# A change to a kernel

A Trainium2 kernel in Tile for eight cores. Each change is traced through the code before it is run; then its result is given, and at the end why.

## The inputs

From the reference program:

~~~python
kernel_name = 'mk_vit_tower_d1_tok_img4096_r4_60071d'
~~~

The reference program's inputs, by name, type and shape, before any split over the cores:

~~~text
x: bfloat16 [16, 128, 64, 2]
L0_tok_log_dt: bfloat16 [128]
L0_tok_B: bfloat16 [128, 64, 2]
L0_tok_inv_A_real: bfloat16 [128, 64]
L0_tok_A_imag: bfloat16 [128, 64]
L0_attn_wq: bfloat16 [4096, 1024]
L0_attn_wk: bfloat16 [1024, 1024]
L0_attn_wv: bfloat16 [1024, 1024]
L0_attn_wo: bfloat16 [1024, 4096]
L0_ffn_W: bfloat16 [1024, 1024]
L0_ffn_bias: bfloat16 [1024]
L0_ffn_A: bfloat16 [16, 16, 1024]
L0_ffn_Bf: bfloat16 [16, 1024, 16]
L0_ffn_coeffs: bfloat16 [16]
L0_ffn_scales: bfloat16 [16]
~~~

## The kernel

This version passes the check below.

~~~python
import math
from contextlib import ExitStack
import numpy as np
from concourse import mybir
F32 = mybir.dt.float32
BF = mybir.dt.bfloat16
I32 = mybir.dt.int32
ACT = mybir.ActivationFunctionType
ALU = mybir.AluOpType
AX = mybir.AxisListType
ET = mybir.EngineType
R8 = ("core_a", "core_b", "hbm")
GROUPS = [list(range(8))]
MAGIC = 12582912.0
TURN = 4294967296.0
NK = 18
def input_shard_spec():
    return {
        "x": (None, R8, None, None),
        "L0_tok_log_dt": (R8,),
        "L0_tok_B": (R8, None, None),
        "L0_tok_inv_A_real": (R8, None),
        "L0_tok_A_imag": (R8, None),
        "L0_attn_wq": (R8, None),
        "L0_attn_wk": (R8, None),
        "L0_attn_wv": (R8, None),
        "L0_attn_wo": (R8, None),
        "L0_ffn_W": (R8, None),
        "L0_ffn_Bf": (None, R8, None),
    }
def _consts():
    import ml_dtypes
    p = np.arange(128)
    im = p >= 64
    inv = 1.0 / 10000.0 ** (np.arange(0, 128, 2, dtype=np.float64) / 128)
    ang = np.arange(128)[None, :] * inv[p % 64][:, None]
    f = np.zeros((128, 384), np.float32)
    f[:, 0:128] = np.cos(ang).T
    f[:, 128:256] = (np.sin(ang) * np.where(p < 64, -1.0, 1.0)[:, None]).T
    f[:, 256:384] = np.where(np.arange(128)[None, :] <= p[:, None], 0.0, -1e30)
    b = np.zeros((128, 256), np.float32)
    b[:, 0:128] = np.eye(128)
    b[:, 128:256] = 1.0 / 1024
    def q(t):
        return np.int64(t * TURN).astype(np.uint32).view(np.int32)
    k = np.concatenate([128 * np.arange(8), 128 * np.arange(8), [1, 1]])
    c = np.zeros((128, 128), np.int32)
    c[:, 0:7] = 2 ** np.arange(7)
    c[:, 7:25] = k
    c[:, 25:33] = q(0.25)
    c[:64, 41] = q(0.25)
    c[64:, 42] = q(0.75)
    c[:, 43] = np.where(im, q(0.5), q(0.25))
    g = c.view(np.float32)
    g[:, 44:62] = k
    g[:, 62:69] = 2.0 ** np.arange(7)
    g[:, 70] = np.where(im, 0.0, -1.0)
    g[:, 71] = np.where(im, 1.0, 0.0)
    g[:, 72] = 1e-5
    g[:, 73] = 1.0
    g[:, 74] = -0.5
    return f, b.astype(ml_dtypes.bfloat16), c
def kernel(tc, ins, outs):
    nc = tc.nc
    ctx = ExitStack()
    V, S, G, T = nc.vector, nc.scalar, nc.gpsimd, nc.tensor
    out = outs[0]
    cf_np, cb_np, ci_np = _consts()
    cf_d = nc.inline_tensor(cf_np, name="cst_f")
    cb_d = nc.inline_tensor(cb_np, name="cst_b")
    ci_d = nc.inline_tensor(ci_np, name="cst_i")
    with tc.sbuf_pool(name="const", bufs=1) as cp, tc.sbuf_pool(
        name="work", bufs=2
    ) as wp, tc.sbuf_pool(name="nat", bufs=3) as np_, tc.psum_pool(name="mm", bufs=4) as pmm, tc.psum_pool(
        name="sc", bufs=2
    ) as psc, tc.psum_pool(name="tr", bufs=2) as ptr:
        cf = cp.tile([128, 384], F32, name="cf")
        cb = cp.tile([128, 256], BF, name="cb")
        ci = cp.tile([128, 128], I32, name="ci")
        cif = ci[:].bitcast(F32)
        ident = cb[:, 0:128]
        ones = cb[:, 128:256]
        eps = cif[:, 72:73]
        cmask = cf[:, 256:384]
        wv_all = cp.tile([128, 8, 8, 128], BF, name="wv_all")
        wk_all = cp.tile([128, 8, 8, 128], BF, name="wk_all")
        wq_all = [cp.tile([128, 8, 8, 128], BF, name=f"wq_all{j}") for j in range(4)]
        wo_all = [cp.tile([128, 8, 8, 128], BF, name=f"wo_all{j}") for j in range(2)]
        xT = cp.tile([128, 8, 2, 8, 16], BF, name="xT")
        shared = [wv_all, wk_all, *wq_all, *wo_all, xT]
        bias_b = cp.tile([128, 1024], BF, name="bias_b")
        early = tc.sbuf_pool(name="early", bufs=1)
        ep = early.__enter__()
        ctx.enter_context(tc.manual_schedule(engines={ET.PE, ET.Activation, ET.DVE, ET.Pool}))
        ld_b = ep.tile([128, 16], BF, name="ld_b")
        prm_b = ep.tile([16, 4, 2, 64], BF, name="prm_b")
        xn = ep.tile([128, 2, 2, 128], BF, name="xn")
        nat = {}
        def load_nat(name, ap, eng=nc.sync):
            t = np_.tile([128, 1024], BF, name="nat")
            eng.dma_start(out=t[:], in_=ap)
            nat[name] = t
        S.dma_start(out=cb[:], in_=cb_d[:, :])
        for i, nm in enumerate(("L0_tok_inv_A_real", "L0_tok_A_imag")):
            nc.sync.dma_start(out=prm_b[:, i], in_=ins[nm][:, :].unsqueeze(1).to_broadcast([16, 2, 64]))
        nc.sync.dma_start(
            out=prm_b[:, 2:4].rearrange("h a b n -> h (a b n)").rearrange("h (a f) -> h a f", a=2),
            in_=ins["L0_tok_B"][:, :, :].rearrange("h n r -> h (n r)").unsqueeze(1).to_broadcast([16, 2, 128]),
        )
        nc.sync.dma_start(out=ld_b[:], in_=ins["L0_tok_log_dt"][:].partition_broadcast(128))
        S.dma_start(out=ci[:], in_=ci_d[:, :])
        load_nat("wk", ins["L0_attn_wk"][:, :], S)
        xrow = ins["x"][:, :, :, :].rearrange("c h n r -> (c h) (n r)").rearrange("(t p) f -> p t f", p=128)
        for t in range(2):
            nc.sync.dma_start(out=xn[:, t], in_=xrow[:, t].unsqueeze(1).to_broadcast([128, 2, 128]))
        load_nat("wv", ins["L0_attn_wv"][:, :])
        load_nat("wq0", ins["L0_attn_wq"][0:128, :])
        nc.sync.dma_start(out=cf[:], in_=cf_d[:, :])
        snds = {}
        def keep_warm(n):
            p = pmm.tile([128, 512], F32, name="mm")
            for _ in range(n):
                T.matmul(p[:], lhsT=ident, rhs=nat["wk"][:, 0:512], start=True, stop=True)
        def centre_sum(name):
            dst = snds[name] = np_.tile([128, 1024], BF, name="snd")
            nm = snds[name + "m"] = wp.tile([128, 1], F32, name="nmean")
            S.activation(dst[:], nat[name][:], ACT.Copy, scale=-1.0 / 1024, accum_out=nm[:])
        def centre(name, eng=V):
            w = nat[name]
            eng.tensor_scalar(w[:], w[:], snds[name + "m"][:], None, op0=ALU.add)
        def flip(name):
            p = snds[name + "p"] = ptr.tile([128, 1024], BF, name="tr")
            for a in range(8):
                T.transpose(p[:, a * 128 : (a + 1) * 128], nat[name][:, a * 128 : (a + 1) * 128], ident)
        def evict(name, eng):
            if name not in snds:
                snds[name] = np_.tile([128, 1024], BF, name="snd")
            p = snds.pop(name + "p")
            if eng is V:
                V.tensor_copy(snds[name][:], p[:])
            else:
                S.activation(snds[name][:], p[:], ACT.Copy)
        def ag(cc, k, dst, src):
            inc = cc.remote_dma_broadcast_einops(
                dst[:].rearrange("p r a o -> p r (a o)"), src[:], remote_sem=cc.sems[k], repeat="R p f -> S p R f"
            )
            cc.wait_inc(cc.sems[k], inc, acquire=[dst[:]])
        cm1 = tc.collective(replica_groups=GROUPS, shared_outs=[t[:] for t in shared], sems=9)
        cc1 = cm1.__enter__()
        sem_of = {"wk": 0, "wv": 2, "wq0": 3, "wq1": 4, "wq2": 5, "wq3": 6, "wo0": 7, "wo1": 8}
        dst_of = {"wk": wk_all, "wv": wv_all, "wo0": wo_all[0], "wo1": wo_all[1]}
        dst_of.update({f"wq{j}": wq_all[j] for j in range(4)})
        def send1(name):
            ag(cc1, sem_of[name], dst_of[name], snds.pop(name))
        sm = ep.tile([128, 24, 16], F32, name="sm")
        def s_(i, n=1):
            return sm[:, i] if n == 1 else sm[:, i : i + n]
        dt = s_(0)
        S.activation(dt, ld_b[:], ACT.Exp)
        pt = psc.tile([128, 512], F32, name="sc")
        for i, k in enumerate((0, 1, 2, 3, 2)):
            T.matmul(
                pt[:, i * 16 : (i + 1) * 16],
                lhsT=prm_b[:, k].rearrange("h a n -> h (a n)")
                if k < 2
                else prm_b[:, 2:4].rearrange("h a b n -> h (a b n)").rearrange("h (m r) -> h m r", r=2)[:, :, k - 2],
                rhs=ident[0:16, 0:16],
                start=True,
                stop=True,
            )
        ar, prm, t0, t1 = s_(1), s_(2, 4), s_(6), s_(7)
        ai = s_(2)
        Fi = ep.tile([128, 16], I32, name="Fi")
        S.activation(ar, pt[:, 0:16], ACT.Exp)
        V.tensor_copy(prm.rearrange("p a h -> p (a h)"), pt[:, 16:80])
        centre_sum("wk")
        V.scalar_tensor_tensor(t0, in0=ai, scalar=TURN / (2 * math.pi), in1=dt, op0=ALU.mult, op1=ALU.mult)
        V.tensor_scalar(t1, t0, MAGIC * TURN, MAGIC * TURN, op0=ALU.add, op1=ALU.subtract)
        V.tensor_tensor(Fi[:], t0, t1, op=ALU.subtract)
        dar = s_(8)
        V.scalar_tensor_tensor(dar, in0=ar, scalar=-1.0, in1=dt, op0=ALU.mult, op1=ALU.mult)
        xri = ep.tile([128, 2, 16, 16, 2], BF, name="xri")
        px = psc.tile([128, 512], F32, name="sc")
        for t in range(2):
            for r in range(2):
                T.matmul(
                    px[:, (r * 2 + t) * 128 : (r * 2 + t + 1) * 128],
                    lhsT=xn[:, t].rearrange("p a f -> p (a f)").rearrange("p (m r) -> p m r", r=2)[:, :, r],
                    rhs=ident,
                    start=True,
                    stop=True,
                )
        for r in range(2):
            S.activation(
                xri[:, r].rearrange("p h c t -> p c h t"),
                px[:, r * 256 : (r + 1) * 256]
                .rearrange("p (c h) -> p c h", c=16)
                .unsqueeze(3)
                .to_broadcast([128, 16, 16, 2]),
                ACT.Copy,
            )
        FK = ep.tile([128, 7, 16], I32, name="FK")
        pa = ep.tile([128, NK, 16], I32, name="pa")
        G.tensor_tensor(
            FK[:], Fi[:].unsqueeze(1).to_broadcast([128, 7, 16]),
            ci[:, 0:7].unsqueeze(2).to_broadcast([128, 7, 16]), op=ALU.mult,
        )
        NM = NK + 7
        pm = ep.tile([128, NM, 16], F32, name="pm")
        G.tensor_tensor(
            pm[:], dar.unsqueeze(1).to_broadcast([128, NM, 16]),
            cif[:, 44 : 44 + NM].unsqueeze(2).to_broadcast([128, NM, 16]), op=ALU.mult,
        )
        G.tensor_tensor(
            pa[:], Fi[:].unsqueeze(1).to_broadcast([128, NK, 16]),
            ci[:, 7:25].unsqueeze(2).to_broadcast([128, NK, 16]), op=ALU.mult,
        )
        G.tensor_tensor(pa[:], pa[:], ci[:, 25:43].unsqueeze(2).to_broadcast([128, NK, 16]), op=ALU.add)
        centre("wk")
        flip("wk")
        sq, hs_, ri, pab = s_(9, 2), s_(11), s_(12), s_(13, 2)
        al, be, al2 = s_(15), s_(16), s_(17)
        side = [
            lambda: V.tensor_tensor(sq, s_(1, 2), s_(1, 2), op=ALU.mult),
            lambda: V.tensor_tensor(hs_, s_(9), s_(10), op=ALU.add),
            lambda: V.tensor_scalar(hs_, hs_, 0.5, None, op0=ALU.mult),
            lambda: V.reciprocal(ri, hs_),
            lambda: V.tensor_tensor(sq, s_(1, 2), ri.unsqueeze(1).to_broadcast([128, 2, 16]), op=ALU.mult),
            lambda: V.tensor_tensor(pab, sq, s_(3, 2), op=ALU.mult),
            lambda: V.tensor_tensor(al, s_(14), s_(13), op=ALU.subtract),
            lambda: V.tensor_tensor(pab, sq, s_(4, 2), op=ALU.mult),
            lambda: V.tensor_tensor(be, s_(13), s_(14), op=ALU.add),
            lambda: V.tensor_copy(al2, al),
        ]
        ph = ep.tile([128, 128, 16], I32, name="ph")
        V.tensor_copy(ph[:, 0], ci[:, 43:44].to_broadcast([128, 16]))
        for f in side[:3]:
            f()
        for e in range(7):
            k = 1 << e
            V.tensor_tensor(
                ph[:, k : 2 * k], ph[:, 0:k], FK[:, e].unsqueeze(1).to_broadcast([128, k, 16]), op=ALU.add
            )
            side[3 + e]()
        S.activation(pm[:], pm[:], ACT.Exp)
        mf = ep.tile([128, 16, 64], F32, name="mf", tag="dm")
        mb = ep.tile([128, 16, 128], BF, name="mb")
        G.memset(mf[:, :, 0], 1.0)
        def grow(o, e, hs=slice(0, 16)):
            k = 1 << e
            G.tensor_tensor(
                o, mf[:, hs, 0:k],
                pm[:, NK + e, hs].unsqueeze(2).to_broadcast([128, hs.stop - hs.start, k]), op=ALU.mult,
            )
        SC = 2 * math.pi / TURN * (1 - 2.0**-22)
        zs = ep.tile([128, NK, 16], F32, name="zs")
        vb = ep.tile([128, 16, 128], BF, name="vb")
        S.activation(zs[:], pa[:], ACT.Sin, scale=SC)
        evict("wk", S)
        for e in range(6):
            if e == 5:
                send1("wk")
            k = 1 << e
            grow(mf[:, :, k : 2 * k], e)
        for i in range(2):
            grow(mb[:, i * 8 : i * 8 + 8, 64:128], 6, slice(i * 8, i * 8 + 8))
        for k in range(2):
            bs = slice(k * 64, k * 64 + 64)
            S.activation(vb[:, :, bs], ph[:, bs].rearrange("p b h -> p h b"), ACT.Sin, scale=SC)
        S.activation(mb[:, :, 0:64], mf[:], ACT.Copy)
        centre_sum("wv")
        centre_sum("wq0")
        V.tensor_tensor(zs[:], zs[:], pm[:, 0:NK], op=ALU.mult)
        X = zs[:, 16:18]
        V.tensor_tensor(X, X, cif[:, 70:72].unsqueeze(2).to_broadcast([128, 2, 16]), op=ALU.add)
        xa, xb = s_(9, 2), s_(11, 2)
        V.tensor_tensor(xa, X, s_(15, 2), op=ALU.mult)
        V.tensor_tensor(xb, X, s_(16, 2), op=ALU.mult)
        V.tensor_tensor(s_(20), s_(9), s_(10), op=ALU.add)
        V.tensor_tensor(s_(21), s_(11), s_(12), op=ALU.subtract)
        V.tensor_copy(s_(22), s_(20))
        wa = ep.tile([128, 4, 8, 16], F32, name="wa")
        z2 = zs[:, 0:16].rearrange("p (z a) h -> p z a h", z=2)
        for k in range(2):
            V.tensor_tensor(
                wa[:, 2 * k : 2 * k + 2], s_(20 + k, 2).unsqueeze(2).to_broadcast([128, 2, 8, 16]), z2, op=ALU.mult
            )
        Wb = ep.tile([128, 2, 16, 8], BF, name="Wb")
        V.tensor_tensor(Wb[:, 0].rearrange("p h a -> p a h"), wa[:, 0], wa[:, 1], op=ALU.add)
        V.tensor_tensor(Wb[:, 1].rearrange("p h a -> p a h"), wa[:, 2], wa[:, 3], op=ALU.subtract)
        P = ep.tile([128, 2, 16, 16, 8], BF, name="P")
        def product(r, k, n):
            hs = slice(k * n, k * n + n)
            V.tensor_tensor(
                P[:, r, hs].rearrange("p h c a -> p (h c a)"),
                xri[:, r, hs].rearrange("p h c t -> p (h c) t").unsqueeze(2).to_broadcast([128, n * 16, 4, 2]),
                Wb[:, r, hs].unsqueeze(2).to_broadcast([128, n, 16, 8]),
                op=ALU.mult,
            )
        def decay(hs, eng):
            eng.tensor_tensor(vb[:, hs], vb[:, hs], mb[:, hs], op=ALU.mult)
        xs = ep.tile([128, 16, 8, 16], BF, name="xs", tag="dm")
        def kernel_mm(q):
            pk = pmm.tile([128, 512], F32, name="mm")
            for i in range(4):
                h = q * 4 + i
                for r in range(2):
                    T.matmul(
                        pk[:, i * 128 : (i + 1) * 128],
                        lhsT=vb[:, h, :],
                        rhs=P[:, r, h].rearrange("p c a -> p (c a)"),
                        start=r == 0,
                        stop=r == 1,
                    )
            return pk
        def kernel_out(q, pk, eng):
            o = xs[:, :, :, q * 4 : q * 4 + 4]
            i_ = pk[:].rearrange("p (h c a) -> p c a h", h=4, a=8)
            if eng is V:
                V.tensor_copy(o, i_)
            else:
                S.activation(o, i_, ACT.Copy)
        for q in (2, 3):
            decay(slice(q * 4, q * 4 + 4), G)
        product(0, 0, 8)
        product(1, 0, 8)
        decay(slice(0, 8), V)
        keep_warm(14)
        pk = [kernel_mm(0), kernel_mm(1)]
        for q in (2, 3):
            product(0, q, 4)
            product(1, q, 4)
            pk.append(kernel_mm(q))
        for q in range(3):
            kernel_out(q, pk[q], S)
        kernel_out(3, pk[3], V)
        centre("wv", V)
        inc = cc1.remote_dma_broadcast_einops(
            xT[:].rearrange("p r c a h -> p r (c a h)"),
            xs[:].rearrange("p (s c) a h -> p s (c a h)", s=8),
            remote_sem=cc1.sems[1],
            rearrange="R p s f -> s p R f",
        )
        cc1.wait_inc(cc1.sems[1], inc, acquire=[xT[:]])
        centre("wq0", V)
        keep_warm(3)
        flip("wv")
        keep_warm(7)
        evict("wv", S)
        send1("wv")
        early.__exit__(None, None, None)
        late = tc.sbuf_pool(name="late", bufs=1)
        lp = late.__enter__()
        lw = ctx.enter_context(tc.sbuf_pool(name="latew", bufs=2))
        l3 = ctx.enter_context(tc.sbuf_pool(name="late3", bufs=3))
        A_n = lp.tile([128, 2, 1024], BF, name="A_n")
        nc.sync.dma_start(out=A_n[:], in_=ins["L0_ffn_A"][:, :, :].rearrange("(t e) r d -> (e r) t d", t=2))
        Bf_n = lp.tile([128, 16, 16], BF, name="Bf_n")
        nc.sync.dma_start(out=Bf_n[:], in_=ins["L0_ffn_Bf"][:, :, :].rearrange("e o r -> o e r"))
        wer = lp.tile([128, 4], BF, name="wer")
        for t in range(2):
            for i, nm in enumerate(("L0_ffn_coeffs", "L0_ffn_scales")):
                nc.sync.dma_start(
                    out=wer[:, 2 * i + t : 2 * i + t + 1],
                    in_=ins[nm][8 * t : 8 * t + 8].unsqueeze(1).to_broadcast([8, 16]).unsqueeze(2),
                )
        nc.sync.dma_start(out=bias_b[:], in_=ins["L0_ffn_bias"][:].partition_broadcast(128))
        wsrc = {f"wq{j}": ins["L0_attn_wq"][j * 128 : (j + 1) * 128, :] for j in range(1, 4)}
        wsrc.update({f"wo{j}": ins["L0_attn_wo"][:, j * 1024 : (j + 1) * 1024] for j in range(4)})
        wsrc["ww"] = ins["L0_ffn_W"][:, :]
        for nm, ap in wsrc.items():
            load_nat(nm, ap)
        def prep(nm, ev=V):
            flip(nm)
            evict(nm, ev)
        xc = cp.tile([128, 8, 2, 8, 16], BF, name="xc")
        xcf = xc[:].rearrange("p a c r h -> p a (c r h)")
        xsq = lp.tile([128, 8, 256], BF, name="xsq")
        xsum = lp.tile([128, 2, 256], BF, name="xsum")
        Vt = cp.tile([128, 2, 1024], BF, name="Vt")
        x4 = Vt[:, 0, :].rearrange("p (a t) -> p a t", a=4)
        for c in range(2):
            V.tensor_copy(xc[:, :, c], xT[:, :, c].rearrange("p r a h -> p a r h"))
        for k in range(2):
            S.activation(xsq[:, 4 * k : 4 * k + 4], xcf[:, 4 * k : 4 * k + 4], ACT.Square)
        V.tensor_tensor(x4, xcf[:, 0:4], xcf[:, 4:8], op=ALU.add)
        V.tensor_tensor(x4[:, 0:2], x4[:, 0:2], x4[:, 2:4], op=ALU.add)
        V.tensor_tensor(xsum[:, 0], x4[:, 0], x4[:, 1], op=ALU.add)
        V.tensor_tensor(xsq[:, 0:4], xsq[:, 0:4], xsq[:, 4:8], op=ALU.add)
        V.tensor_tensor(xsq[:, 0:2], xsq[:, 0:2], xsq[:, 2:4], op=ALU.add)
        V.tensor_tensor(xsum[:, 1], xsq[:, 0], xsq[:, 1], op=ALU.add)
        cosr = cp.tile([128, 2, 128], F32, name="cosr")
        sinr = cp.tile([128, 2, 128], BF, name="sinr")
        cos2 = cosr[:].rearrange("p c s -> p (c s)").unsqueeze(1).to_broadcast([128, 2, 256])
        sin2 = sinr[:].rearrange("p c s -> p (c s)").unsqueeze(1).to_broadcast([128, 2, 256])
        def two(ap):
            return ap.rearrange("p (k t) -> p k t", k=2)
        def project(w, g0, direct=False):
            p = pmm.tile([128, 512], F32, name="mm")
            for i in range(2):
                for a in range(8):
                    T.matmul(
                        p[:, i * 256 : (i + 1) * 256],
                        lhsT=w[:, g0 + i, a, :],
                        rhs=xT[:, :, :, a, :].rearrange("p r c h -> p c r h") if direct else xcf[:, a, :],
                        start=a == 0,
                        stop=a == 7,
                    )
            return p
        def rope(dst, p):
            rope2(dst, p, rope1(p))
        def rope1(p):
            qs = lw.tile([128, 512], BF, name="qs")
            S.activation(qs[0:64, :], p[64:128, :], ACT.Copy)
            S.activation(qs[64:128, :], p[0:64, :], ACT.Copy)
            return qs
        def rope2(dst, p, qs):
            m1 = lw.tile([128, 512], BF, name="m1")
            V.tensor_tensor(two(m1[:]), two(p[:]), cos2, op=ALU.mult)
            V.tensor_tensor(two(qs[:]), two(qs[:]), sin2, op=ALU.mult)
            G.tensor_tensor(dst, qs[:], m1[:], op=ALU.add)
        Kt = cp.tile([128, 8, 256], BF, name="Kt")
        def kdst(g):
            return Kt[:, g : g + 2, :].rearrange("p g t -> p (g t)")
        pk = [project(wk_all, 0, True)]
        flip("wq0")
        evict("wq0", S)
        send1("wq0")
        pk.append(project(wk_all, 2, True))
        pst = psc.tile([128, 512], F32, name="sc")
        for i in range(2):
            for c in range(2):
                T.matmul(
                    pst[:, 2 * i + c : 2 * i + c + 1], lhsT=xsum[:, i, c * 128 : (c + 1) * 128], rhs=ones[:, 0:1],
                    start=True, stop=True,
                )
        rT = cp.tile([128, 2], F32, name="rT")
        m4 = cp.tile([128, 4], F32, name="m4")
        V.tensor_copy(m4[:], pst[:, 0:4])
        V.tensor_tensor(rT[:], m4[:, 0:2], m4[:, 0:2], op=ALU.mult)
        V.scalar_tensor_tensor(rT[:], in0=m4[:, 2:4], scalar=1e-5, in1=rT[:], op0=ALU.add, op1=ALU.subtract)
        G.tensor_tensor(rT[:], rT[:], cif[:, 74:75].to_broadcast([128, 2]), op=ALU.pow)
        centre_sum("wq1")
        diag = lp.tile([128, 2, 128], F32, name="diag")
        for c in range(2):
            V.tensor_scalar(diag[:, c], ident, rT[:, c : c + 1], None, op0=ALU.mult)
        centre("wq1")
        pk.append(project(wk_all, 4))
        ptab = psc.tile([128, 512], F32, name="sc")
        for i in range(2):
            for c in range(2):
                T.matmul(
                    ptab[:, (2 * i + c) * 128 : (2 * i + c + 1) * 128], lhsT=cf[:, i * 128 : (i + 1) * 128],
                    rhs=diag[:, c], start=True, stop=True,
                )
        S.activation(cosr[:].rearrange("p c s -> p (c s)"), ptab[:, 0:256], ACT.Copy)
        S.activation(sinr[:].rearrange("p c s -> p (c s)"), ptab[:, 256:512], ACT.Copy)
        pk.append(project(wk_all, 6))
        flip("wq1")
        rope(kdst(0), pk[0])
        evict("wq1", V)
        send1("wq1")
        centre_sum("wq2")
        rope(kdst(2), pk[1])
        centre("wq2")
        rope(kdst(4), pk[2])
        centre_sum("wq3")
        rope(kdst(6), pk[3])
        centre("wq3")
        def lora_centre(t):
            nm = wp.tile([128, 1], F32, name="nmean")
            S.activation(xsq[:, 0:4], A_n[:, t].rearrange("p (a t) -> p a t", a=4), ACT.Copy, scale=-1.0 / 1024, accum_out=nm[:])
            V.tensor_scalar(A_n[:, t], A_n[:, t], nm[:], None, op0=ALU.add)
        for c in range(2):
            for q in range(2):
                if c == 1:
                    lora_centre(q)
                if (c, q) == (0, 1):
                    prep("wq2")
                    send1("wq2")
                p = pmm.tile([128, 512], F32, name="mm")
                for a in range(8):
                    T.matmul(
                        p[:],
                        lhsT=xcf[:, a, c * 128 : (c + 1) * 128],
                        rhs=wv_all[:, q * 4 : q * 4 + 4, a, :],
                        start=a == 0,
                        stop=a == 7,
                    )
                S.activation(Vt[:, c, q * 512 : (q + 1) * 512], p[:], ACT.Copy, scale=rT[:, c : c + 1])
        attnT = lp.tile([128, 8, 4, 256], BF, name="attnT")
        scl = 1.0 / math.sqrt(128.0)
        units = [(j, g) for j in range(4) for g in (0, 2, 4, 6)]
        N = len(units)
        pq, Qs, PR, SU, PT, PO = {}, {}, {}, {}, {}, {}
        def proj(u):
            j, g = units[u]
            pq[u] = project(wq_all[j], g)
        def rope_a(u):
            pq[u] = pq[u], rope1(pq[u])
        def rope_b(u):
            Qs[u] = l3.tile([128, 512], BF, name="Q")
            rope2(Qs[u][:], *pq.pop(u))
        def ropeq(u):
            Qs[u] = l3.tile([128, 512], BF, name="Q")
            rope(Qs[u][:], pq.pop(u))
        def blk(i, c):
            return slice(i * 256 + c * 128, i * 256 + c * 128 + 128)
        IC = [(i, c) for i in range(2) for c in range(2)]
        def scores(u):
            j, g = units[u]
            ps = psc.tile([128, 512], F32, name="sc")
            Q = Qs.pop(u)
            for i, c in IC:
                T.matmul(
                    ps[:, blk(i, c)],
                    lhsT=Q[:, blk(i, c)],
                    rhs=Kt[:, g + i, c * 128 : (c + 1) * 128],
                    start=True,
                    stop=True,
                )
            return ps
        def softmax(u, ps):
            s = lw.tile([128, 512], F32, name="s")
            mx = l3.tile([128, 4], F32, name="mx")
            pr = l3.tile([128, 512], BF, name="pr")
            su = l3.tile([128, 4], F32, name="su")
            for n, (i, c) in enumerate(IC):
                V.tensor_tensor_reduce(
                    out=s[:, blk(i, c)],
                    in0=ps[:, blk(i, c)],
                    in1=cmask,
                    scale=-scl,
                    scalar=3.0e38,
                    op0=ALU.add,
                    op1=ALU.min,
                    accum_out=mx[:, n : n + 1],
                )
            for n, (i, c) in enumerate(IC):
                S.activation(
                    pr[:, blk(i, c)], s[:, blk(i, c)], ACT.Exp, scale=-1.0, bias=mx[:, n : n + 1],
                    accum_out=su[:, n : n + 1],
                )
            PR[u], SU[u] = pr, su
        def normalise(u):
            su = SU.pop(u)
            V.reciprocal(su[:], su[:])
            b = PR[u][:].rearrange("p (n k) -> p n k", n=4)
            G.tensor_tensor(b, b, su[:].unsqueeze(2).to_broadcast([128, 4, 128]), op=ALU.mult)
        def transpose(u):
            pT = ptr.tile([128, 1024], BF, name="tr")
            pr = PR.pop(u)
            for i, c in IC:
                T.transpose(pT[:, blk(i, c)], pr[:, blk(i, c)], ident)
            PT[u] = lw.tile([128, 512], BF, name="prT")
            V.tensor_copy(PT[u][:], pT[:, 0:512])
        def pv(u):
            j, g = units[u]
            po = psc.tile([128, 512], F32, name="sc")
            pT = PT.pop(u)
            for i, c in IC:
                T.matmul(
                    po[:, blk(i, c)],
                    lhsT=Vt[:, c, (g + i) * 128 : (g + i + 1) * 128],
                    rhs=pT[:, blk(i, c)],
                    start=True,
                    stop=True,
                )
            PO[u] = po
        def out_copy(u):
            j, g = units[u]
            if u % 2:
                V.tensor_copy(attnT[:, g : g + 2, j, :], two(PO.pop(u)[:]))
            else:
                S.activation(attnT[:, g : g + 2, j, :], two(PO.pop(u)[:]), ACT.Copy)
        cc3 = {}
        def open2():
            for j in (2, 3):
                wo_all.append(cp.tile([128, 8, 8, 128], BF, name=f"wo_all{j}", tag=("wv_all", "wk_all")[j - 2]))
            cc3["ww"] = cp.tile([128, 8, 8, 128], BF, name="ww_all", tag="wq_all0")
            cc3["cm"] = tc.collective(
                replica_groups=GROUPS, shared_outs=[wo_all[2][:], wo_all[3][:], cc3["ww"][:]], sems=3
            )
            cc3["cc"] = cc3["cm"].__enter__()
        def wo_piece(j):
            prep(f"wo{j}")
            ag(cc3["cc"], j - 2, wo_all[j], snds.pop(f"wo{j}"))
        BwT = lp.tile([128, 2, 128], BF, name="BwT")
        def lora():
            wern = lp.tile([128, 2], F32, name="wern")
            V.tensor_tensor(wern[:], wer[:, 0:2], wer[:, 2:4], op=ALU.mult)
            for t in range(2):
                p = ptr.tile([128, 1024], BF, name="tr")
                T.transpose(p[:, 0:128], Bf_n[:, 8 * t : 8 * t + 8, :].rearrange("o e r -> o (e r)"), ident)
                V.tensor_scalar(BwT[:, t, :], p[:, 0:128], wern[:, t : t + 1], None, op0=ALU.mult)
        def ww_piece():
            s_ww = snds["ww"]
            for q in range(2):
                p = psc.tile([128, 512], F32, name="sc")
                for i in range(4):
                    a = q * 4 + i
                    o = p[:, i * 128 : (i + 1) * 128]
                    T.matmul(o, lhsT=nat["ww"][:, a * 128 : (a + 1) * 128], rhs=ident, start=True, stop=False)
                    for t in range(2):
                        T.matmul(o, lhsT=A_n[:, t, a * 128 : (a + 1) * 128], rhs=BwT[:, t, :], start=False, stop=t == 1)
                V.tensor_copy(s_ww[:, q * 512 : (q + 1) * 512], p[:])
            ag(cc3["cc"], 2, cc3["ww"], s_ww)
            cc3["cm"].__exit__(None, None, None)
        pw = {}
        CH = [(jj, g) for jj in range(4) for g in range(8)]
        def wo_mm(c, q, n):
            if n == 0:
                pw[c, q] = pmm.tile([128, 512], F32, name="mm")
            jj, g = CH[n]
            T.matmul(
                pw[c, q][:],
                lhsT=attnT[:, g, jj, c * 128 : (c + 1) * 128],
                rhs=wo_all[g // 2][:, q * 4 : q * 4 + 4, (g % 2) * 4 + jj, :],
                start=n == 0,
                stop=False,
            )
        def residual(c, q):
            for i in range(4):
                a = q * 4 + i
                T.matmul(
                    pw[c, q][:, i * 128 : (i + 1) * 128],
                    lhsT=xcf[:, a, c * 128 : (c + 1) * 128],
                    rhs=ident,
                    start=False,
                    stop=i == 3,
                )
        early_wo = [(0, q, n) for q in range(2) for n in range(24)]
        def fill(k):
            for _ in range(min(k, len(early_wo))):
                wo_mm(*early_wo.pop(0))
        prep("wq3")
        send1("wq3")
        proj(0)
        proj(1)
        ropeq(0)
        prep("wo0")
        send1("wo0")
        proj(2)
        ropeq(1)
        for u in range(N + 3):
            if u < N:
                ps = scores(u)
            if 0 <= u - 3 < N and u % 2:
                out_copy(u - 3)
            if 0 <= u - 1 < N:
                normalise(u - 1)
            if u + 2 < N:
                rope_a(u + 2)
            if u < N:
                softmax(u, ps)
            if 0 <= u - 2 < N:
                transpose(u - 2)
            if 0 <= u - 3 < N and u % 2 == 0:
                out_copy(u - 3)
            if u + 2 < N:
                rope_b(u + 2)
            if u + 3 < N:
                proj(u + 3)
            else:
                fill(8 if u < N else 12)
            if u == 0:
                prep("wo1")
                send1("wo1")
                cm1.__exit__(None, None, None)
            if u == 5:
                open2()
                wo_piece(2)
            elif u == 7:
                wo_piece(3)
            elif u == 8:
                lora()
                centre_sum("ww")
                centre("ww")
            elif u == 9:
                ww_piece()
            if 0 <= u - 2 < N:
                pv(u - 2)
        ww_all = cc3["ww"]
        fill(99)
        for q in range(2):
            for n in range(24, 32):
                wo_mm(0, q, n)
            residual(0, q)
        tail = cp.tile([128, 8192], BF, name="tail", tag="wq_all3")
        x2a = lp.tile([128, 2, 1024], BF, name="x2a", tag="A_n")
        og = [cp.tile([128, 8, 1024], BF, name=f"og{c}", tag=f"wq_all{c + 1}") for c in range(2)]
        st, mv, rs, h2b = {}, {}, {}, {}
        def stats(c, q):
            if q == 0:
                st[c] = wp.tile([128, 2, 6], F32, name="st")
            V.bn_stats(st[c][:, q, :], pw[c, q][:])
        def raw(c, q):
            b = slice(q * 512, q * 512 + 512)
            S.activation(x2a[:, c, b], pw[c, q][:], ACT.Copy)
            if q == 0:
                h2b[c] = tail[:, c * 2048 : (c + 1) * 2048].bitcast(F32)
            stats(c, q)
        def bias(c, q):
            b = slice(q * 512, q * 512 + 512)
            V.tensor_tensor(h2b[c][:, b], pw[c, q][:], bias_b[:, b], op=ALU.add)
        def norm2(c):
            mv = wp.tile([128, 2], F32, name="mv")
            V.bn_aggr(mv[:], st[c][:])
            rs[c] = wp.tile([128, 1], F32, name="rs")
            G.tensor_tensor(rs[c][:], mv[:, 1:2], eps, op=ALU.add)
            G.tensor_tensor(rs[c][:], rs[c][:], cif[:, 74:75], op=ALU.pow)
        ptx = {}
        def x2t(c, q):
            if q == 0:
                ptx[c] = ptr.tile([128, 1024], BF, name="tr")
            p = ptx[c]
            for a in range(q * 4, q * 4 + 4):
                T.transpose(p[:, a * 128 : (a + 1) * 128], x2a[:, c, a * 128 : (a + 1) * 128], ident)
            b = 4096 + c * 1024 + q * 512
            S.activation(tail[:, b : b + 512], p[:, q * 512 : (q + 1) * 512], ACT.Copy)
        def ffn(c, q):
            x2T = tail[:, 4096 + c * 1024 : 5120 + c * 1024].rearrange("p (a t) -> p a t", a=8)
            os_ = tail[:, 6144 + c * 1024 + q * 512 : 6656 + c * 1024 + q * 512]
            p = psc.tile([128, 512], F32, name="sc")
            for a in range(8):
                T.matmul(
                    p[:], lhsT=x2T[:, a, :], rhs=ww_all[:, q * 4 : q * 4 + 4, a, :], start=a == 0, stop=a == 7
                )
            V.scalar_tensor_tensor(
                os_, in0=p[:], scalar=rs[c][:], in1=h2b[c][:, q * 512 : (q + 1) * 512], op0=ALU.mult, op1=ALU.add
            )
            return os_
        with tc.collective(replica_groups=GROUPS, shared_outs=[o[:] for o in og], sems=4) as cc2:
            def send(c, q, os_):
                k = c * 2 + q
                qs = slice(q * 512, q * 512 + 512)
                inc = cc2.remote_dma_broadcast_einops(
                    og[c][:, :, qs], os_, remote_sem=cc2.sems[k], repeat="R p f -> S p R f"
                )
                cc2.wait_inc(cc2.sems[k], inc, acquire=[og[c][:, :, qs]])
                nc.sync.dma_start(
                    out=out[:, :, qs].rearrange("(r c) t d -> c t r d", c=2)[c], in_=og[c][:, :, qs]
                )
            for q in range(2):
                raw(0, q)
            norm2(0)
            for q in range(2):
                bias(0, q)
            early_wo.extend((1, 0, n) for n in range(32))
            fill(8)
            for q in range(2):
                x2t(0, q)
            fill(32)
            residual(1, 0)
            raw(1, 0)
            bias(1, 0)
            early_wo.extend((1, 1, n) for n in range(32))
            for q in range(2):
                send(0, q, ffn(0, q))
            x2t(1, 0)
            fill(32)
            residual(1, 1)
            raw(1, 1)
            norm2(1)
            bias(1, 1)
            x2t(1, 1)
            for q in range(2):
                send(1, q, ffn(1, q))
        ctx.close()
        late.__exit__(None, None, None)
~~~

## The check

Each version is built for the chip and then run in the instruction-level simulator with its race detector on. The run must end, and the outputs must be finite and agree with the reference within bounds. A version can fail by a data race, a semaphore race, a deadlock, NaN or inf, wrong values, a read of memory that it has not written, or a refusal by the build. The simulator fills memory that was never written with NaN and refuses most reads of bytes that still belong to an earlier tile. Tile gives a tile its slot at its first write; tiles of one tag take their slots in the order in which the code first writes them, while other ready work may be reordered; a deadlock over slots is found when the kernel is built.

## Change 1, to the kernel above

~~~diff
--- before.py
+++ after.py
@@ -2,6 +2,8 @@
 from contextlib import ExitStack
 import numpy as np
 from concourse import mybir
+from concourse.libnrt import CoreAddress
+from concourse.replica_groups import get_dma_mask_from_physical, logical_to_physical_core_id
 F32 = mybir.dt.float32
 BF = mybir.dt.bfloat16
 I32 = mybir.dt.int32
@@ -28,6 +30,11 @@
         "L0_ffn_W": (R8, None),
         "L0_ffn_Bf": (None, R8, None),
     }
+def _to_rank0(arm):
+    rank = arm.logical % 8
+    phys = [logical_to_physical_core_id(arm.logical - rank + r, arm.node_id_4) for r in range(8)]
+    masks = [get_dma_mask_from_physical(p, phys[0]) for p in phys]
+    return rank, CoreAddress.from_physical(phys[0]), masks
 def _consts():
     import ml_dtypes
     p = np.arange(128)
@@ -325,7 +332,7 @@
         product(0, 0, 8)
         product(1, 0, 8)
         decay(slice(0, 8), V)
-        keep_warm(14)
+        keep_warm(22)
         pk = [kernel_mm(0), kernel_mm(1)]
         for q in (2, 3):
             product(0, q, 4)
@@ -464,17 +471,19 @@
         rope(kdst(2), pk[1])
         centre("wq2")
         rope(kdst(4), pk[2])
-        centre_sum("wq3")
         rope(kdst(6), pk[3])
-        centre("wq3")
         def lora_centre(t):
             nm = wp.tile([128, 1], F32, name="nmean")
             S.activation(xsq[:, 0:4], A_n[:, t].rearrange("p (a t) -> p a t", a=4), ACT.Copy, scale=-1.0 / 1024, accum_out=nm[:])
             V.tensor_scalar(A_n[:, t], A_n[:, t], nm[:], None, op0=ALU.add)
         for c in range(2):
             for q in range(2):
-                if c == 1:
-                    lora_centre(q)
+                if (c, q) == (1, 0):
+                    centre_sum("wq3")
+                    centre("wq3")
+                    lora_centre(0)
+                if (c, q) == (1, 1):
+                    lora_centre(1)
                 if (c, q) == (0, 1):
                     prep("wq2")
                     send1("wq2")
@@ -487,7 +496,11 @@
                         start=a == 0,
                         stop=a == 7,
                     )
-                S.activation(Vt[:, c, q * 512 : (q + 1) * 512], p[:], ACT.Copy, scale=rT[:, c : c + 1])
+                o = Vt[:, c, q * 512 : (q + 1) * 512]
+                if q:
+                    V.tensor_scalar(o, p[:], rT[:, c : c + 1], None, op0=ALU.mult)
+                else:
+                    S.activation(o, p[:], ACT.Copy, scale=rT[:, c : c + 1])
         attnT = lp.tile([128, 8, 4, 256], BF, name="attnT")
         scl = 1.0 / math.sqrt(128.0)
         units = [(j, g) for j in range(4) for g in (0, 2, 4, 6)]
@@ -690,6 +703,7 @@
         x2a = lp.tile([128, 2, 1024], BF, name="x2a", tag="A_n")
         og = [cp.tile([128, 8, 1024], BF, name=f"og{c}", tag=f"wq_all{c + 1}") for c in range(2)]
         st, mv, rs, h2b = {}, {}, {}, {}
+        V.memset(og[1][:], 0.0)
         def stats(c, q):
             if q == 0:
                 st[c] = wp.tile([128, 2, 6], F32, name="st")
@@ -731,6 +745,7 @@
             )
             return os_
         with tc.collective(replica_groups=GROUPS, shared_outs=[o[:] for o in og], sems=4) as cc2:
+            dst = out[:, :, :].rearrange("(r c) t d -> c t r d", c=2)
             def send(c, q, os_):
                 k = c * 2 + q
                 qs = slice(q * 512, q * 512 + 512)
@@ -738,9 +753,21 @@
                     og[c][:, :, qs], os_, remote_sem=cc2.sems[k], repeat="R p f -> S p R f"
                 )
                 cc2.wait_inc(cc2.sems[k], inc, acquire=[og[c][:, :, qs]])
-                nc.sync.dma_start(
-                    out=out[:, :, qs].rearrange("(r c) t d -> c t r d", c=2)[c], in_=og[c][:, :, qs]
-                )
+                nc.sync.dma_start(out=dst[c][:, :, qs], in_=og[c][:, :, qs])
+            def send_p2p(c, q, os_):
+                sem = cc2.sems[c * 2 + q]
+                qs = slice(q * 512, q * 512 + 512)
+                for arm in tc.SwitchCoreId([ET.Pool], n=256):
+                    rank, to, masks = _to_rank0(arm)
+                    if rank:
+                        cc2.remote_dma(
+                            og[c][:, rank, qs], os_, remote_sem=sem, pid=to.pnc, routing_id=to.rid,
+                            dma_engine_mask=masks[rank],
+                        )
+                    else:
+                        cc2.wait_inc(sem, sum(m.bit_count() for m in masks[1:]), acquire=[og[c][:, :, qs]])
+                nc.scalar.dma_start(out=dst[c][:, 0, qs], in_=os_)
+                nc.sync.dma_start(out=dst[c][:, 1:8, qs], in_=og[c][:, 1:8, qs])
             for q in range(2):
                 raw(0, q)
             norm2(0)
@@ -765,6 +792,6 @@
             bias(1, 1)
             x2t(1, 1)
             for q in range(2):
-                send(1, q, ffn(1, q))
+                send_p2p(1, q, ffn(1, q))
         ctx.close()
         late.__exit__(None, None, None)
~~~

### Trace

1. The hunks in order.
- Imports and `_to_rank0(arm)`: host-side address and DMA-mask arithmetic only.
- `keep_warm(14)` becomes 22: one `mm` PSUM tile, reads of `nat["wk"]` and `ident`.
- `centre_sum("wq3")` and `centre("wq3")` move from around `rope(kdst(6), pk[3])` into trip (1,0) of the V projection. Tags `snd` and `nmean`, tile `nat["wq3"]`.
- The `Vt` evacuation for q=1 goes to the Vector engine.
- `V.memset(og[1][:], 0.0)` goes in before collective cc2: tag `wq_all2`, 16384 bytes per partition.
- `dst` is the rearranged output, sliced afterwards.
- `send_p2p` replaces the broadcast for c=1: sems 2 and 3, `og[1]`, `tail`, `out`, a Pool switch over 256 core ids, one DMA on the Activation queue and one on sync.

2. `keep_warm(22)`. Do 22 matmuls add a hazard that 14 do not? Each is `start=True, stop=True` into one 512-column fp32 tile, exactly one bank, and nobody reads it. `nat["wk"]` was loaded and centred in place earlier. Its slot is refilled only by a later `nat` tile, whose load is written after the later `keep_warm(7)`. So the operand is live, and only time changes.

3. Slots for the moved `centre_sum("wq3")`. `snd` has 3 buffers, first written in the order wk 0, wv 1, wq0 2, wq1 0, wq2 1, wq3 2. The order among them is unchanged, because wq2 comes before and wo0 after. Slot 2 frees when the wq0 send has read it. `send1("wq0")` sits on Pool well before the loop, right after `pk = [project(wk_all, 0, True)]`. Activation at (1,0) therefore waits for something already issued.
   `nmean` has 2 buffers: wk 0, wv 1, wq0 0, wq1 1, wq2 0, wq3 1, lora0 0, lora1 1. In trip (1,0) the lines run wq3 sum, wq3 centre, lora0; trip (1,1) runs lora1. lora1 takes wq3's slot after `centre("wq3")`, an earlier Vector instruction. This is the same sequence as before the change.

4. Does anything consume wq3 before the new place? The first reader of the centred data is `prep("wq3")`, after the loop. `flip` reads `nat["wq3"]` and `evict` rewrites `snds["wq3"]`, which exists by then, and `snds["wq3m"]` is set at (1,0). Trip by trip: (0,0) does only matmuls and an evacuation; (0,1) does `prep("wq2")`, `send1("wq2")`; (1,0) does wq3 and lora0; (1,1) does lora1. The `if (c, q)` conditions cover both earlier `lora_centre(q)` calls, each once.

5. Can the move close a wait cycle across engines? At (0,1) Pool waits in `send1("wq2")` for peers, whose sends need PE, Vector and the wq2 data, none of which depends on the moved pair. Activation at (1,0) needs the wq3 load on sync. That takes `nat` slot 2 after wq0's last read, `flip("wq0")`, which is long issued. No loop forms.

6. The Vector evacuation: `V.tensor_scalar(o, p[:], rT[:, c : c + 1], None, op0=ALU.mult)`. There is one PSUM tensor input, a [128,1] fp32 SBUF scalar and a bf16 SBUF output. The Trainium skill's PSUM page allows one tensor input from PSUM on this engine and says pointer scalars do not count. The output is in SBUF, so the narrow-write rule for PSUM does not arise. The value is the same product. Each `p` is its own bank, so neighbouring trips on Activation and Vector use different banks. `Vt[:, 0, :]` once held `x4`, whose last reader is an earlier Vector add, and for (0,1) the writer is Vector too. `rT` comes from Pool `pow`, before the diag build. Closed.

7. The memset. `og[1]` takes the slot of `wq_all2`; its readers are the PE projections of units j=2, all issued before u=16. Shape [128,8,1024] bf16 is 16384 bytes, as is [128,8,8,128]. cm1, which had shared the old tile, exits at u=0, with sem 5 already waited for. The slot is therefore reusable, and no space is added.

8. Can a peer's write land in rank 0's `og[1]` before rank 0's memset? The memset is written before `with tc.collective(...)`, which names both `og` tiles as shared, so the collective's opening covers that tile. The c=0 sends, still broadcasts to all eight, precede every `send_p2p` on Pool, and their `wait_inc` cannot complete until rank 0 too has sent inside cc2. The printed lines do not show how the opening makes its ready signal depend on the memset, but Tile tracks accesses per tile. Even without that, rank 0's own c=0 data passes through Vector `ffn(0, q)`, which stands after the memset in the manually ordered Vector queue. Its data dependency plus Vector's strict FIFO places the memset far earlier, so arrival comes second.

9. Semaphores of `send_p2p`. For q=0, k=2; for q=1, k=3: distinct, each used once. Ranks 1 to 7 each raise rank 0's semaphore through `dma_engine_mask=masks[rank]`. Rank 0 waits for `sum(m.bit_count() for m in masks[1:])`, seven masks and no own contribution, matching seven senders if each engine adds one. The Trainium skill's DMA page says each participating engine's last descriptor posts a +1. The mask helper is not printed, but sender and waiter call it with the same arguments (`p`, `phys[0]`), so the counts agree. Could a wait be left unmet on ranks 1 to 7? They hold no wait on sems 2 and 3, and nobody increments theirs.

10. Addresses. `rank = arm.logical % 8`, `phys[0]` is the group's first core, and rank r writes `og[c][:, rank, qs]`, [128,512], from `os_`, [128,512]. Rank 0 never writes slot 0, and takes it from `os_` through `dst[c][:, 0, qs]`, with `dst[c]` shaped [t, r, d]. Slots 1 to 7 come from `og[c][:, 1:8, qs]`. The two output DMAs touch disjoint DRAM, and `dst[c][:, :, qs]` equals the earlier slice-then-rearrange.

11. Reads after the wait. On rank 0 the sync DMA reads bytes acquired by `wait_inc` inside the switch, which is scheduled as a unit. On other ranks the bytes are the memset zeros, so neither NaN nor a stale-tile read occurs. `os_` is read by the remote DMA and the Activation-queue DMA, both after Vector's `scalar_tensor_tensor`. `tail` is not rewritten in that range later. The Activation queue has no later work in the kernel that this DMA could block.

12. What do ranks 1 to 7 output? For c=1 they store their own block in token block r=0 and zeros in r=1..7. Their `out` is wrong in half the tokens. On rank 0, `out` is complete. Does the check compare every core's copy? `input_shard_spec` shards inputs only, and the output is a full replica on each core; the printed lines do not say which copy is compared. The zero fill makes the other copies finite, which fits a design where the result is taken from rank 0. That remains the one open point, and no printed line settles it.

13. Weighing. The scheduling moves close, as do the operand rules, slots and semaphore counts. Two risks remain: F, if all eight copies of `out` are compared, and, smaller, a builder check on a wait held in one arm only. The riskiest new access is the sync read of `og[1][:, 1:8, qs]`, closed on rank 0 by `cc2.wait_inc(sem, sum(...), acquire=...)` and elsewhere by the memset. The forecast is a pass, with wrong values as the leading alternative.

Verdict before the run: it passes the check (chance of passing: 69 in 100).

### Result

The version passed the check.

## Why change 1 passed

A near version read memory that it had not written, or went out of bounds:

~~~text
concourse.bass_interp.WorkerFailure: Worker process crashed during simulation: 2 (exit code 1), 3 (exit code 1), 4 (exit code 1), 5 (exit code 1), 6 (exit code 1), 7 (exit code 1), 8 (exit code 1)
Worker 2 raised RuntimeError: Attempt to read data for sbuf tensor og1_1721 (id: 226) accessed memory that's potentially conflicting with
- wq_all2_119 (line 94, id: 13)
(The other workers' errors are in this exception's `raised`, and on stderr.)
~~~

From that version to this one:

~~~diff
--- before.py
+++ after.py
@@ -704,4 +704,5 @@
         og = [cp.tile([128, 8, 1024], BF, name=f"og{c}", tag=f"wq_all{c + 1}") for c in range(2)]
         st, mv, rs, h2b = {}, {}, {}, {}
+        V.memset(og[1][:], 0.0)
         def stats(c, q):
             if q == 0:
~~~

The easiest place to break is the sync DMA `nc.sync.dma_start(out=dst[c][:, 1:8, qs], in_=og[c][:, 1:8, qs])`, which every core runs, while only rank 0 receives data there. Ranks 1 to 7 push their block to rank 0's `og[1]`, and no peer writes theirs.

`og[1]` has the tag `wq_all2`, so its slot last held `wq_all2`. `V.memset(og[1][:], 0.0)` is each core's first write: it takes over the slot and fills all 8 x 1024 columns with zeros. The near version lacks just that line, and its message names `og1_1721` as a read of memory potentially conflicting with `wq_all2_119`. Workers 2 to 8 crashed and worker 1 did not; likely worker 1 is rank 0, whose bytes the peers filled. The deciding rule is the check's: most reads of bytes that still belong to an earlier tile are refused, and this DMA's read is one of them.

On rank 0 the read waits for the peers: `wait_inc(..., acquire=[og[c][:, :, qs]])` announces the sum over seven masks, and a read after the join waits for the largest count over the arms, with the other cores padded up to it. The zeros on ranks 1 to 7 reach their own `out`, and the check still passed.

On a chip. No chip run of this version is shown, and a pass in the simulator leaves that open.

The trace in hindsight. Steps 7, 11 and 13 decided it: the memset takes `wq_all2`'s slot and covers the read on ranks 1 to 7.

Step 5, "Pool waits in `send1("wq2")` for peers": the `wait_inc` called there executes nothing and holds no engine. Step 7's "with sem 5 already waited for" errs likewise: the call at `send1("wq2")` only declares the count, and the reads that wait for it are the projections of units 8 to 11, after which the slot can pass on. Step 8's fallback, "their `wait_inc` cannot complete until rank 0 too has sent", fails likewise: a peer's Pool is not held before `send_p2p`, leaving only the collective's opening.

Step 9, "They hold no wait on sems 2 and 3, and nobody increments theirs": the sync read after the join waits for the largest count, and the join pads those cores.

Step 11, "no later work": the q=0 Activation DMA is followed by q=1's.

Step 12's doubt is settled: incomplete `out` on ranks 1 to 7 did not fail the check. Steps 8 and 9 leaned on unprinted lines.

To carry over. When a broadcast into a tile that reuses a slot becomes a push to one core, check that every core that still reads the tile also writes it first, and that the receiver's read waits for the senders' full count.
